# A change to a kernel

A Trainium2 kernel in raw Bass. Each change is traced through the code before it is run; then its result is given, and at the end why.

## The inputs

The reference program's inputs, by name, type and shape:

~~~text
x: float32 [6250, 128]
src: int32 [106250]
dst: int32 [106250]
edge_attr_20: float32 [106250, 20]
edge_weight: float32 [106250]
L0_gnn_W: float32 [128, 128]
L0_gnn_b: float32 [128]
L0_gnn_gamma: float32 [128]
L0_gnn_beta: float32 [128]
L1_gnn_W_in2f: float32 [128, 128]
L1_gnn_W_f1: float32 [128, 20]
L1_gnn_b_f1: float32 [128]
L1_gnn_W_f2: float32 [128, 128]
L1_gnn_b_f2: float32 [128]
L1_gnn_W_o1: float32 [128, 128]
L1_gnn_b_o1: float32 [128]
L1_gnn_W_o2: float32 [128, 128]
L1_gnn_b_o2: float32 [128]
L2_gnn_theta_w: float32 [4, 128, 128]
L2_gnn_theta_b: float32 [4, 128]
L2_gnn_phi_w: float32 [4, 128, 128]
L2_gnn_phi_b: float32 [4, 128]
L3_gnn_W1: float32 [128, 128]
L3_gnn_b1: float32 [128]
L3_gnn_W2: float32 [128, 128]
L3_gnn_b2: float32 [128]
~~~

## The kernel

This version passes the check below. Parts that the changes do not touch are left out, as marked.

~~~python
import concourse.bass as bass
from concourse import mybir
from contextlib import ExitStack
P = 128
N = 6250
E = 106250
F = 128
K_ATTR = 20
NT = -(-N // P)
N_PAD = NT * P
GROUP = 7
SIZES = [6] * 7 + [5, 2]
STARTS = [sum(SIZES[:g]) for g in range(len(SIZES))]
# ... lines 14 to 16 left out
HALF = 16
T = -(-E // (P * UNROLL)) * UNROLL
# ... lines 19 to 22 left out
SLOTS = 32
BUFS = 4
SPAN = BUFS * HALF
ROUNDS = T // SPAN
# ... lines 27 to 34 left out
ALPHA = 0.01
# ... lines 36 to 39 left out
LAYERS = 4
KA = QUAD * K_ATTR + 1
NW = 5 + 2 * LAYERS
COLS = 32
OWN = 28
BATCH = (COLS - OWN) * P
LAST = T // COLS - 1
# ... lines 47 to 51 left out
assert T % SPAN == 0 and SPAN == 2 * SLOTS
assert SPAN == 2 * COLS and COLS == SLOTS and PART * CHUNKS == NT and QUAD * CHUNKS <= OWN < COLS
assert ONE + N_PAD < 0x7F00 and BATCH % SPREAD == 0
assert sum(SIZES) == NT and max(SIZES) <= GROUP and T % BLOCK == 0 and E < E_PAD
def pieces(n, per):
    return [(t, min(per, n - t)) for t in range(0, n, per)]
def gnn_kernel(nc, x, src, dst, edge_attr, edge_weight, w0, b0, gamma, beta, w_in2f, w_f1, b_f1,
# ... lines 59 to 63 left out
    ds = bass.ds
    ctx = ExitStack()
    with ctx:
# ... lines 67 to 71 left out
        def sem(name, phase=True):
            s = ctx.enter_context(nc.semaphore(name))
            if phase:
                cleared.append(s)
            return s
# ... lines 77 to 84 left out
        table = dram("table", (N_PAD, F))
# ... lines 86 to 100 left out
        BASE = sb("BASE", [P, NT, F])
# ... lines 102 to 120 left out
        WORK = sb("WORK", [P, 4 * HALF * F])
        RUN = WORK[:, :].rearrange("p (b t f) -> p b t f", b=BUFS, t=HALF)
# ... lines 123 to 136 left out
        idx_max = sb("idx_max", [P, NT], i32)
# ... lines 138 to 155 left out
        NR = sb("NR", [P, 2, GROUP, F])
# ... lines 157 to 163 left out
        WT = sb("WT", [P, 2, F])
# ... lines 165 to 169 left out
        WE = sb("WE", [P, LAYERS, 2 * F])
        W12 = sb("W12", [P, 2, F])
        cols = sb("cols", [P, 6])
        rowb = sb("rowb", [1, 4 + 2 * LAYERS, F])
        bias_o2 = sb("bias_o2", [P, F])
        bias_g = sb("bias_g", [P, 2, F])
        bias_e = sb("bias_e", [P, LAYERS, F])
# ... lines 177 to 199 left out
        def gsl(g, first=0, n=None):
            a = STARTS[g] + first
# ... lines 202 to 220 left out
        stored = [sem(f"stored{i}") for i in range(BUFS)]
        zeroed = [sem(f"zeroed{i}") for i in range(2)]
        rows_in = [sem(f"rows_in{i}") for i in range(2)]
        fill_in = [sem(f"fill_in{i}") for i in range(2)]
        attr_in = [sem(f"attr_in{i}") for i in range(2)]
        acc_in = [sem(f"acc_in{i}") for i in range(2)]
        spread, compared = sem("spread"), sem("compared")
        attr_turned, attr_sb = sem("attr_turned"), sem("attr_sb")
        hidden, gelu_done, filtered = sem("hidden"), sem("gelu_done"), sem("filtered")
        expanded, messaged = sem("expanded"), sem("messaged")
        summed, totalled = sem("summed"), sem("totalled")
        held = {e.engine: sem(f"held_{n}") for n, e in (("sp", nc.sync), ("pool", nc.gpsimd))}
        based, bn_ready, bn_root, bn_done = sem("based"), sem("bn_ready"), sem("bn_root"), sem("bn_done")
        rows_used, var_ready, std_ready = sem("rows_used"), sem("var_ready"), sem("std_ready")
        norm_ready, feat_ready = sem("norm_ready"), sem("feat_ready")
        turned, turned_sb = sem("turned"), sem("turned_sb")
        projected, table_ready, evicted = sem("projected"), sem("table_ready"), sem("evicted")
        table_out = sem("table_out")
        agg_turned, agg_sb, agg_projected = sem("agg_turned"), sem("agg_sb"), sem("agg_projected")
        split, rest, split_mid, split_low = sem("split"), sem("rest"), sem("split_mid"), sem("split_low")
        keys_in = [sem(f"keys_in{i}") for i in range(2)]
        onehot, oh_used = sem("onehot"), sem("oh_used")
# ... lines 243 to 249 stand in the diff
        x_in = sem("x_in", phase=False)
        prepared = sem("prepared", phase=False)
# ... lines 252 to 258 stand in the diff
        def clear():
            with nc.Block() as block:
                @block.sync
                def _(sp):
                    sp.sem_clear(range(cleared[0].num, cleared[-1].num + 1))
        class Steps:
            def __init__(self, eng, s):
                self.eng, self.s, self.n = eng, s, 0
            def did(self, ins):
                self.n += 1
                return ins.then_inc(self.s, 1)
            def join(self):
                wait(self.eng, self.s, self.n)
            def then(self, ins):
                self.did(ins)
                self.join()
        with nc.Block() as block:
            @block.gpsimd
            def _(pool):
                pool.memset(SRC[:, 0:T], 0).then_inc(consts, 1)
                pool.memset(DP[:, 1:T + 1], N).then_inc(consts, 1)
                pool.memset(DP[:, 0:1], -1).then_inc(consts, 1)
                pool.memset(WEIGHT[:], 0.0).then_inc(consts, 1)
# ... lines 282 to 284 left out
                st.did(pool.iota(iota_pi[:], [[1, 1]], base=0, channel_multiplier=1))
                st.did(pool.iota(iota_i[:], [[1, P]], base=0, channel_multiplier=0))
                st.join()
                pool.affine_select(out=ident[:], in_=ones[:], compare_op=ALU.is_equal, fill=0.0,
                                   base=0, pattern=[[-1, P]], channel_multiplier=1)
                pool.affine_select(out=lower[:], in_=ones[:], compare_op=ALU.is_ge, fill=0.0,
                                   base=0, pattern=[[-1, P]], channel_multiplier=1)
                pool.affine_select(out=upper[:], in_=ones[:], compare_op=ALU.is_ge, fill=0.0,
                                   base=0, pattern=[[1, P]], channel_multiplier=-1)
# ... lines 294 to 325 left out
            def _(act):
# ... lines 327 to 333 left out
                load(raw[:, 5:5 + LAYERS, :], theta_w.rearrange("l o i -> o l i"))
                load(raw[:, 5 + LAYERS:NW, :], phi_w.rearrange("l o i -> o l i"))
# ... lines 336 to 342 left out
                load(rowb[:, 4:4 + LAYERS, :], theta_b.rearrange("(a l) n -> a l n", a=1))
                load(rowb[:, 4 + LAYERS:, :], phi_b.rearrange("(a l) n -> a l n", a=1))
                act.wait_ge(loads_a, n)
        clear()
        with nc.Block() as block:
            @block.tensor
            def _(pe):
# ... lines 350 to 355 left out
                for l in range(LAYERS):
                    for k, first in ((4 + l, True), (4 + LAYERS + l, False)):
                        m = nc.tensor.matmul(bank(5)[:, l * F:(l + 1) * F], ones[0:1, :], rowb[:, k, :],
                                             start=first, stop=not first)
# ... lines 360 to 370 left out
            def _(act):
                for k in range(NW):
                    act.wait_ge(pe_done, k + 1)
                    p = bank(k % 4)[:, 0:F]
                    if k < 2:
                        last = act.copy(WT[:, k, :], p)
                    elif k in (2, 4):
                        g, lin = (WF2G, WF2L) if k == 2 else (WO2G, WO2L)
                        act.activation(g[:], p, ACT.Copy, scale=SMU_G)
                        last = act.activation(lin[:], p, ACT.Copy, scale=ALPHA)
                    elif k == 3:
                        last = act.copy(WO1[:], p)
                    else:
                        which, l = divmod(k - 5, LAYERS)
                        last = act.copy(WE[:, l, 0:F] if which == 0 else BASE[:, l, :], p)
                    last.then_inc(cp_done, 1)
# ... lines 387 to 389 left out
                act.copy(bias_e[:, :, :].rearrange("p a b -> p (a b)"), bank(5))
# ... lines 391 to 394 left out
                act.activation(cols[:, 5:6], cols[:, 4:5], ACT.Copy, scale=SMU_S)
            @block.gpsimd
            def _(pool):
# ... lines 398 to 402 left out
                pool.affine_select(out=G[:, 0, :], in_=ones[:], compare_op=ALU.is_equal, fill=0.0,
                                   base=1, pattern=[[-1, P]], channel_multiplier=1)
                pool.affine_select(out=G[:, 1, :], in_=ones[:], compare_op=ALU.is_ge, fill=0.0,
                                   base=1 - P, pattern=[[-1, P]], channel_multiplier=1)
# ... lines 407 to 412 left out
            def _(dve):
# ... lines 414 to 448 left out
                dve.tensor_tensor(WE[:, :, F:2 * F], BASE[:, 0:LAYERS, :], WE[:, :, 0:F], ALU.subtract)
# ... lines 450 to 484 left out
        def node_norm(act, g):
# ... lines 486 to 490 left out
            for t in range(n):
                i = act.activation(FE[:, s, t, :], X[:, STARTS[g] + t, :], ACT.Relu,
                                   bias=norm[:, s, 2, t:t + 1], scale=norm[:, s, 1, t:t + 1])
# ... lines 494 to 505 left out
        def store_table(sp):
            for g in range(NG):
                sp.wait_ge(table_ready, g + 1)
                sp.dma_start(group_rows(table, g), TBL[:, gsl(g), :]).then_inc(table_out, 16)
# ... lines 510 to 512 left out
        with nc.Block() as block:
            @block.vector
            def _(dve):
                st = Steps(dve, order_v)
                le, tile, upto, last, first, has, root, node = (tmpn[:, k, :] for k in range(8))
# ... lines 518 to 568 left out
                st.then(dve.tensor_copy(first, bank(7)[:, 0:NT]))
                dve.tensor_tensor(deg[:], last_pad[:, 1:NT + 1], first, ALU.subtract).then_inc(cp_done, 1)
# ... lines 571 to 585 left out
                st.then(dve.tensor_single_scalar(last, last_pad[:, 1:NT + 1], -1.0, ALU.add))
# ... lines 587 to 589 left out
                for o, row in ((idx_sum, ROW_SUM), (idx_max, ROW_MAX)):
                    st.then(dve.tensor_single_scalar(le, last, -float(row), ALU.add))
# ... lines 592 to 595 left out
                st.then(dve.tensor_tensor(le, first, node, ALU.subtract))
# ... lines 597 to 646 left out
            def _(act):
# ... lines 648 to 669 left out
                for g in range(NG):
                    h = HT[:, STARTS[g] * P:(STARTS[g] + SIZES[g]) * P]
                    act.activation(h, h, ACT.Identity, bias=bnp[:, 6:7], scale=bnp[:, 4:5])\
# ... lines 673 to 676 left out
            def _(pool):
                pool.iota(KEYS_I, [[P, NT], [0, SPREAD]], base=ONE, channel_multiplier=1)
                pool.wait_ge(blocks_ready, 1)
                pool.wait_ge(blocks_out, 32)
                for k, tiles in enumerate(splits):
# ... lines 682 to 685 left out
                    total.rows[k] += 16 * len(tiles)
            @block.sync
            def _(sp):
# ... lines 689 to 707 left out
                for k in range(ACCS):
                    rows = acc_dram[k].rearrange("(p t) f -> p (t f)", p=P)
                    for a, w in pieces((NT + 1) * F, HALF * F):
                        store(rows[:, a:a + w], zeros[:, 0:w])
                rows = carry_rows[0].rearrange("(p t) f -> p (t f)", p=P)
                for a, w in pieces((NT + 1) * F, HALF * F):
                    store(rows[:, a:a + w], zeros[:, 0:w])
                sp.wait_ge(src_sb, 3 * TB)
                rows = src_keys.rearrange("(t p) -> t p", p=P)
                store(rows[0:T // P * P, :].rearrange("(b t) p -> t b p", t=P), keyt[:, 0:T // P, :])
                store(rows[T // P * P:T, :], keyt[0:T % P, T // P, :])
                for k in range(2):
                    rows = src_rows[k, :].rearrange("(t p) -> t p", p=P)
                    full = T // P
                    store(rows[0:full * P, :].rearrange("(b t) p -> t b p", t=P), srct[:, k, 0:full, :])
                    store(rows[full * P:T, :], srct[0:T - full * P, k, full, :])
# ... lines 724 to 728 left out
        def run_ends(pool, index, g):
            wait(pool, rows_used, g - 1)
            for t in range(SIZES[g]):
                k = STARTS[g] + t
                pool.indirect_dma_start(NR[:, g % 2, t, :], None, run_rows,
                                        table_row(run_rows, index[:, k:k + 1])).then_inc(rows_landed[g % 2], 16)
        def whole_rows(dve, st, g, base, index, back):
            s = g % 2
            if "table" in back:
                dve.wait_ge(tbl_back[g], 16)
            if "x" in back:
                dve.wait_ge(x_back[g], 16)
            dve.wait_ge(rows_landed[s], base[s] + 16 * sum(SIZES[s:g + 1:2]))
            dve.wait_ge(carry_in[g], 16)
            rows = NR[:, s, 0:SIZES[g], :]
            st.then(dve.tensor_tensor(rows, rows, CARRY[:, gsl(g), :], ALU.max if index is idx_max else ALU.add))
        def update(block, index, base, post, norm_x, weights, finish, before, scatter=False, save=False, back=()):
            on_v, on_a = finish
            lag = 2 if norm_x else 1
# ... lines 748 to 757 left out
            def _(pool):
                before["pool"](pool)
                for g in range(NG):
                    run_ends(pool, index, g)
                    if g == 0:
                        before["carry_out"](pool)
                    if scatter and g > lag:
                        firsts_out(pool, g - lag - 1)
                if scatter:
                    for g in range(NG - lag - 1, NG):
                        firsts_out(pool, g)
                before["carry_clear"](pool)
                if scatter:
                    pool.wait_ge(firsts, 16 * NT)
            @block.vector
            def _(dve):
                st = Steps(dve, order_v)
                before["dve"](dve, st)
                def front(g):
                    s = g % 2
                    whole_rows(dve, st, g, base, index, back)
                    if not norm_x:
                        wait(dve, turned, g - 1)
                    post(dve, st, g, s).then_inc(rows_used, 1)
                    dve.wait_ge(rows_used, g + 1)
                    if norm_x:
# ... lines 784 to 792 left out
            def _(act):
                before["act"](act)
                def rows(g):
# ... lines 796 to 798 left out
                if norm_x:
                    for g in range(NG + 2):
# ... lines 801 to 804 left out
                        if g >= 2:
                            rows(g - 2)
                else:
                    for g in range(NG):
                        copy_turned(act, g, 0)
                        rows(g)
            @block.tensor
            def _(pe):
                before["pe"](pe)
                for g in range(NG):
                    pe.wait_ge(feat_ready if norm_x else rows_used, g + 1)
                    wait(pe, turned_sb, g)
                    turn_features(pe, g, 0).then_inc(turned, 1)
                    pe.wait_ge(turned_sb, g + 1)
                    wait(pe, table_ready, g - 1 if len(weights) == 1 else g)
                    if on_v is not None and on_a is not None:
                        wait(pe, based, g)
                    for k, weight in enumerate(weights):
                        for t in range(SIZES[g]):
                            first = 2 + 2 * (k if len(weights) > 1 else g % 2)
                            m = nc.tensor.matmul(bank(first + t // 4)[:, t % 4 * F:(t % 4 + 1) * F],
                                                 FT[:, g % 2, t * P:(t + 1) * P], weight,
                                                 start=True, stop=True)
                    m.then_inc(projected, 1)
            @block.sync
            def _(sp):
                before["sp"](sp)
                if save:
                    for g in range(NG):
                        save_x(sp, g, rows_used)
                store_table(sp)
# ... lines 836 to 845 stand in the diff
            carry_dram = carry_rows[1 if maximum else 0]
            tail = ((0, 8), (8, 4), (12, 4))
            stored_all = [16 * ROUNDS] * (BUFS - 1) + [16 * (ROUNDS - 1 + len(tail))]
            def rest_banks(g):
                return products(g, 2 * (g % 3))
            def pool_part(pool):
                def body(it, first=False):
                    for j in range(SPAN):
                        b, k = j // HALF, j % HALF
                        if k == 0:
                            c = it * BUFS + b
                            hold(pool, staged, c + 1)
                            hold(pool, stored[b], it * 16)
                            hold(pool, reduced, (c - 1) * HALF)
                        if j % COLS >= OWN and not (first and j < COLS):
                            continue
                        pool.indirect_dma_start(RUN[:, b, k, :], None, table,
                                                table_row(table, stage[:, b, k:k + 1]))\
                            .then_inc(landed[j % SLOTS], 16)
                body(0, first=True)
                pool.addr_align(256, max_nops=8)
                with pool.Fori(1, ROUNDS) as it:
                    body(it)
# ... lines 869 to 874 left out
            def carry_clear(pool):
# ... lines 876 to 879 left out
                hold(pool, patched, pbase + 32)
            def act_part(act):
                def indices(c, b):
                    wait(act, reduced, (c - BUFS + 1) * HALF)
                    act.copy(stage[:, b, :], SRCF[:, ds(c * HALF, HALF)]).then_inc(staged, 1)
# ... lines 885 to 888 left out
                def mixed(it, first=False, last=False):
                    for h in range(1 if first else 0, 2):
                        c = it * BUFS + 2 * h + 2
                        more = not (last and h == 1)
# ... lines 893 to 909 left out
                mixed(0, first=True)
                act.addr_align(256, max_nops=8)
                with act.Fori(1, ROUNDS - 1) as it:
                    mixed(it)
                mixed(ROUNDS - 1, last=True)
            def dve_part(dve, st):
                dve.memset(unset[:], neutral_value)
                st.then(dve.memset(RUN[:, BUFS - 1, HALF - 1, :], neutral_value))
                if fill:
# ... lines 919 to 932 left out
                            i = dve.tensor_tensor(PIECES[2][:, gsl(g - 1, t, n), :], ps,
                                                  PIECES[1][:, gsl(g - 1, t, n), :], ALU.subtract)
                        i.then_inc(split_low, 1)
                def one_hot(it, h, c):
                    n = (it * 2 + h) * CHUNKS + c
                    if c == 0:
                        dve.wait_ge(keys_in[1 - h], it * 16 + 16)
                    wait(dve, oh_used, n - 1)
                    shape = [P, PART, BATCH // SPREAD, SPREAD]
                    dve.tensor_tensor(OHOT[:, (h * CHUNKS + c) % 2, :, :].rearrange("p k (a e) -> p k a e", e=SPREAD),
                                      EKEYS[:, 1 - h, :].rearrange("p (a e) -> p a e", e=SPREAD).unsqueeze(1)
                                      .to_broadcast(shape),
                                      keys(c).unsqueeze(2).to_broadcast(shape),
                                      ALU.is_equal).then_inc(onehot, 1)
                def body(it, first=False, last=False):
                    for j in range(SPAN):
                        b, k = j // HALF, j % HALF
                        h, slot = j // COLS, j % COLS
                        t = it * SPAN + j
                        row = RUN[:, b, k, :]
                        if slot >= OWN and not (first and h == 0):
                            if slot == OWN:
# ... lines 955 to 974 stand in the diff
                                          (CONT_R if maximum else CONT)[:, 1:P],
                                          ALU.add if maximum else ALU.mult))
                dve.tensor_tensor_scan(carry_t[:, 1, :], (CHAIN_R if maximum else CHAIN)[:],
                                       carry_t[:, 0, :], neutral_value, op0, op1).then_inc(cp_done, 1)
                dve.wait_ge(pe_done, 2)
                dve.tensor_copy(carried[:], bank(1)[:, 0:P]).then_inc(cp_done, 1)
                if fill:
                    st.then(dve.memset(AF[:], 1.0))
            def pe_part(pe):
                def turn_rows(m, h):
                    pe.wait_ge(e_copied, m)
                    pe.wait_ge(reduced, (m - 1) * COLS + 1)
                    for q in range(COLS - OWN):
                        i = nc.tensor.transpose(bank(4 + h)[:, q * P:(q + 1) * P], TOT[:, h, q * P:(q + 1) * P],
                                                ident[:])
                    i.then_inc(e_turned, 1)
                def gather_rows(m, h, first=False):
                    for c in range(CHUNKS):
                        pe.wait_ge(onehot, (m - 1) * CHUNKS + c + 1)
                        for k in range(PART):
                            for n in range(3):
                                i = nc.tensor.matmul(bank(2 + h)[:, 0:BATCH], PIECES[n][:, c * PART + k, :],
# ... lines 997 to 1000 left out
                        if c == 0 and not first:
# ... lines 1002 to 1004 left out
                gather_rows(1, 1, first=True)
                pe.addr_align(256, max_nops=8)
                with pe.Fori(1, ROUNDS) as it:
# ... lines 1008 to 1011 left out
                nc.tensor.transpose(bank(0)[:, 0:P], RUN[:, BUFS - 1, HALF - 1, :], ident[:]).then_inc(pe_done, 1)
# ... lines 1013 to 1015 left out
            def sp_part(sp):
                def store(c, b, first, n):
                    hold(sp, reduced, c * HALF + first + n)
                    sp.dma_start(run_view[:, ds((c * HALF + first) * F, n * F)],
                                 RUN[:, b, first:first + n, :].rearrange("p t f -> p (t f)")).then_inc(stored[b], 16)
                def load_keys(m, h):
                    hold(sp, onehot, (m - 2) * CHUNKS)
                    sp.dma_start(EKEYS_I[:, h, :], src_keys[ds((m * COLS + OWN) * P, BATCH)]
                                 .rearrange("(a n) -> a n", a=1).to_broadcast([P, BATCH])).then_inc(keys_in[h], 16)
                def restore(g):
                    if "table" in back:
                        sp.dma_start(TBL[:, gsl(g), :], group_rows(table, g)).then_inc(tbl_back[g], 16)
                    if "x" in back:
                        sp.dma_start(X[:, gsl(g), :], group_rows(x_rows, g)).then_inc(x_back[g], 16)
                def body(it, last=False):
                    for b in range(BUFS):
                        c = it * BUFS + b
                        if b % 2 == 1 and not last:
                            load_keys(it * 2 + b // 2 + 2, b // 2)
                        if fill:
                            hold(sp, reduced, c * HALF + HALF // 2)
                            sp.dma_start(fill_view[:, ds(c * HALF * F, HALF * F)], blank)\
                                .then_inc(zeroed[b % 2], 16)
                        if last and b == BUFS - 1:
                            for first, n in tail:
                                store(c, b, first, n)
                        else:
                            store(c, b, 0, HALF)
                load_keys(1, 1)
                if fill:
                    sp.wait_ge(blanked, 1)
                body(0)
                sp.addr_align(256, max_nops=8)
                with sp.Fori(1, ROUNDS - 1) as it:
                    body(it)
                body(ROUNDS - 1, last=True)
                if back:
                    sp.wait_ge(oh_used, LAST * CHUNKS)
                    restore(0)
                hold(sp, patched, pbase + 16)
                for g in range(NG):
                    sp.dma_start(CARRY[:, gsl(g), :], group_rows(carry_dram, g)).then_inc(carry_in[g], 16)
                    if g > 0:
                        restore(g)
                for b in range(BUFS):
                    sp.wait_ge(stored[b], stored_all[b])
                    if fill:
                        sp.wait_ge(zeroed[b % 2], 16 * ITERS)
            return {"pool": pool_part, "act": act_part, "dve": dve_part, "pe": pe_part, "sp": sp_part,
                    "carry_out": carry_out, "carry_clear": carry_clear}
        def layer(maximum, index, post, norm_x, weights, finish, times=0, runs=1, scatter=False,
                  back=(), save=False):
            before = passing(maximum, times, total.patches + times * 32, scatter, back)
            base = [total.rows[s] + times * 16 * sum(SIZES[s::2]) for s in range(2)]
# ... lines 1070 to 1077 stand in the diff
        def post_gcn(bias):
            def post(dve, st, g, s):
                rows = NR[:, s, 0:SIZES[g], :]
                st.then(dve.tensor_tensor(rows, rows, TBL[:, gsl(g), :], ALU.add))
                st.then(dve.tensor_tensor(rows, rows, per_node(g), ALU.mult))
                if bias is None:
                    return dve.scalar_tensor_tensor(X[:, gsl(g), :], rows, 0.0, X[:, gsl(g), :],
                                                    ALU.max, ALU.add)
                return dve.tensor_tensor(FE[:, s, 0:SIZES[g], :], rows,
                                         bias_g[:, bias, :].unsqueeze(1).to_broadcast([P, SIZES[g], F]), ALU.add)
            return post
        def per_node(g):
            return dinv[:, gsl(g)].unsqueeze(2).to_broadcast([P, SIZES[g], F])
        def products(g, b=None):
            b = 2 + 2 * (g % 2) if b is None else b
            for t, n in pieces(SIZES[g], 4):
                yield t, n, bank(b + t // 4)[:, 0:n * F].rearrange("p (t f) -> p t f", f=F)
        def plain_rows(act, g):
            for t, n, ps in products(g):
                i = act.copy(TBL[:, gsl(g, t, n), :], ps)
            i.then_inc(table_ready, 1)
        def gcn_rows(dve, g):
            for t, n, ps in products(g):
                i = dve.tensor_tensor(TBL[:, gsl(g, t, n), :], ps,
                                      dinv[:, gsl(g, t, n)].unsqueeze(2).to_broadcast([P, n, F]), ALU.mult)
            i.then_inc(table_ready, 1)
        def edgeconv_rows(bias, theta_bank=2, phi_bank=4):
            def on_v(dve, g):
                for t, n, ps in products(g, phi_bank):
                    i = dve.tensor_tensor(BASE[:, gsl(g, t, n), :], ps,
                                          bias.unsqueeze(1).to_broadcast([P, n, F]), ALU.add)
                i.then_inc(based, 1)
            def on_a(act, g):
                for t, n, ps in products(g, theta_bank):
                    i = act.copy(TBL[:, gsl(g, t, n), :], ps)
                i.then_inc(table_ready, 1)
            return on_v, on_a
        layer(False, idx_sum, post_gcn(None), True, [WT[:, 1, :]], (None, plain_rows), scatter=True,
              back=("table", "x"))
        QI = UNROLL // QUAD
        attr_view = attr_pad.rearrange("(p t) k -> p (t k)", t=T)
        with nc.Block() as block:
            @block.gpsimd
            def _(pool):
                pool.indirect_dma_start(HX[:, 2 * QUAD - 1, :], None, table,
                                        bass.IndirectOffsetOnAxis(first_dst[:].bitcast(u32), 0))\
                    .then_inc(patched, 16)
                def body(it):
                    for j in range(UNROLL):
                        h, a = j // HALF, j % ACCS
                        n = it * (16 * UNROLL // ACCS) + 16 * (j // ACCS)
                        hold(pool, added[a], n)
                        if j % QUAD == 0:
                            hold(pool, totalled, it * QI + j // QUAD + 1)
                        pool.indirect_dma_start(
                            acc_dram[a],
                            bass.IndirectOffsetOnAxis(stage[:, h, j % HALF:j % HALF + 1].bitcast(u32), 0),
                            TOT[:, j // QUAD % 2, a * F:(a + 1) * F], None, compute_op=ALU.add).then_inc(added[a], 16)
                body(0)
                with pool.Fori(1, ITERS) as it:
                    body(it)
# ... lines 1139 to 1141 left out
            def _(sp):
                def fill(c, h, part, used):
                    n = HALF // 2
                    hold(sp, expanded, used)
                    sp.dma_start(FILL[:, h, part * n:(part + 1) * n, :].rearrange("p t f -> p (t f)"),
                                 fill_view[:, ds((c * HALF + part * n) * F, n * F)]).then_inc(fill_in[h], 16)
                def body(it):
                    for h in range(2):
                        c = it * 2 + h
                        fill(c, h, 0, (c - 2) * HALF + HALF // 2)
                        hold(sp, attr_turned, (c - 1) * CQ)
                        sp.dma_start(AT[:, h, :, 0:KA - 1],
                                     attr_view[:, ds(c * HALF * K_ATTR, HALF * K_ATTR)]
                                     .rearrange("p (q k) -> p q k", q=CQ)).then_inc(attr_in[h], 16)
                        hold(sp, spread, (c - 1) * CQ)
                        sp.dma_start(SROW[:, h, :], src_rows[:, ds(c * HALF * P, HALF * P)])\
                            .then_inc(rows_in[h], 16)
                        fill(c, h, 1, (c - 1) * HALF)
                body(0)
                with sp.Fori(1, ITERS) as it:
                    body(it)
            @block.tensor
            def _(pe):
# ... lines 1165 to 1206 left out
                def body(it, first=False, last=False):
                    for q in range(QI):
                        if not last or q + 2 < QI:
                            turn(it, q + 2)
                            spread_src(it, q + 2)
                        if not last or q + 1 < QI:
                            hide(it, q + 1)
                        filters(it, q)
                        if not first or q > 0:
                            if q > 0:
                                sum_same(it, q - 1)
                            else:
                                sum_same(it - 1, QI - 1)
# ... lines 1220 to 1224 left out
                body(0, first=True)
                with pe.Fori(1, ITERS - 1) as it:
                    body(it)
                body(ITERS - 1, last=True)
                sum_same(ITERS - 1, QI - 1)
            @block.scalar
            def _(act):
# ... lines 1232 to 1236 left out
                def gelu(it, q):
# ... lines 1238 to 1240 left out
                    act.activation(GH[:, q % 2, :], bank(2 + q % 2), ACT.Gelu, scale=SMU_S)\
# ... lines 1242 to 1255 left out
                def body(it, first=False, last=False):
                    for q in range(QI):
                        if not last or q + 2 < QI:
                            copy_attr(it, q + 2)
                        if not last or q + 1 < QI:
                            gelu(it, q + 1)
                        if not first or q > 0:
                            if q > 0:
                                copy_totals(it, q - 1)
                            else:
                                copy_totals(it - 1, QI - 1)
                        indices(it, q)
# ... lines 1268 to 1270 left out
                body(0, first=True)
                with act.Fori(1, ITERS - 1) as it:
                    body(it)
                body(ITERS - 1, last=True)
                copy_totals(ITERS - 1, QI - 1)
            @block.vector
            def _(dve):
                dve.wait_ge(patched, total.patches + 16)
                def expand(it, q):
                    n = it * QI + q
                    h = q // CQ % 2
                    for j in range(QUAD):
# ... lines 1283 to 1287 left out
                        dve.scalar_tensor_tensor(HX[:, s, :], HX[:, s - 1 if s else 2 * QUAD - 1, :],
                                                 KEEP[:, ds(t, 1)], FILL[:, h, k, :], ALU.mult, ALU.add)\
# ... lines 1290 to 1293 left out
                        dve.scalar_tensor_tensor(SAME[:, q % 4, j, :],
                                                 bank(6 + q % 2)[:, j * P:(j + 1) * P], SRCF[:, ds(t, 1)],
                                                 lower[:], ALU.is_equal, ALU.mult,
                                                 accum_out=rank[:, q % 4, j:j + 1]).then_inc(compared, 1)
                def pick_firsts(it, q):
# ... lines 1299 to 1301 left out
                    dve.scalar_tensor_tensor(pick[:, q % 4, :], rank[:, q % 4, :], 1.0,
                                             SCAT[:, ds(n * QUAD, QUAD)], ALU.is_equal, ALU.mult)\
                        .then_inc(picked, 1)
                def message(it, q):
# ... lines 1306 to 1309 left out
                    for j in range(QUAD):
                        dve.scalar_tensor_tensor(MSG[:, q % 2, j, :],
                                                 bank(4 + q % 2)[:, j * F:(j + 1) * F],
                                                 WEIGHT[:, ds(n * QUAD + j, 1)], HX[:, q % 2 * QUAD + j, :],
                                                 ALU.mult, ALU.mult).then_inc(messaged, 1)
                def body(it, last=False):
                    for q in range(QI):
                        if not last or q + 1 < QI:
                            expand(it, q + 1)
                        message(it, q)
                        if not last or q + 1 < QI:
                            pick_firsts(it, q + 1)
                expand(0, 0)
                pick_firsts(0, 0)
                body(0)
                with dve.Fori(1, ITERS - 1) as it:
                    body(it)
                body(ITERS - 1, last=True)
        clear()
        total.patches += 16
        def post_edgeconv(onto_x):
            def post(dve, st, g, s):
                rows = NR[:, s, 0:SIZES[g], :]
                st.then(dve.tensor_tensor(rows, rows, BASE[:, gsl(g), :], ALU.add))
                if onto_x:
                    return dve.scalar_tensor_tensor(X[:, gsl(g), :], rows, 0.0, X[:, gsl(g), :],
                                                    ALU.max, ALU.add)
                return dve.tensor_single_scalar(FE[:, s, 0:SIZES[g], :], rows, 0.0, ALU.max)
            return post
        WE_flat = WE[:, :, :].rearrange("p l f -> p (l f)")
        bias_flat = bias_e[:, :, :].rearrange("p l f -> p (l f)")
        gelu_part = G[:, :, :]
        linear_part = TOT[:, :, :].rearrange("p a (b f) -> p (a b) f", f=F)
        on_v, on_a = edgeconv_rows(bias_e[:, 0, :], 6, 0)
        with nc.Block() as block:
            @block.gpsimd
            def _(pool):
                pool.iota(KEYS_I, [[P, NT], [0, SPREAD]], base=ONE, channel_multiplier=1)
            @block.sync
            def _(sp):
                def table_rows(g):
                    save_x(sp, g, var_ready)
                    sp.wait_ge(table_ready, g + 1)
                    sp.dma_start(group_rows(table, g), TBL[:, gsl(g), :]).then_inc(table_out, 16)
                for g in range(NG):
                    s = g % 2
                    wait(sp, agg_turned, g - 1)
                    for k in range(ACCS):
                        sp.dma_start(ACC[:, s, k, 0:SIZES[g], :], group_rows(acc_dram[k], g))\
                            .then_inc(acc_in[s], 16)
                    if g >= 4:
                        table_rows(g - 4)
                for g in range(NG - 4, NG):
                    table_rows(g)
                sp.wait_ge(table_out, 16 * NG)
                sp.wait_ge(x_saved, 16 * NG)
            @block.vector
# ... lines 1367 to 1397 left out
            def _(pe):
                for g in range(NG + 2):
# ... lines 1400 to 1416 left out
                    if g >= 2:
# ... lines 1418 to 1420 left out
                        for k, first in enumerate((6, 0)):
                            for t in range(SIZES[b]):
                                m = nc.tensor.matmul(bank(first + t // 4)[:, t % 4 * F:(t % 4 + 1) * F],
                                                     FT[:, b % 2, t * P:(t + 1) * P],
                                                     WE[:, 0, k * F:(k + 1) * F], start=True, stop=True)
# ... lines 1426 to 1433 left out
                        m.then_inc(agg_projected, 1)
            @block.scalar
            def _(act):
                for g in range(NG + 2):
                    s = g % 2
                    if g < NG:
                        act.wait_ge(agg_turned, g + 1)
                        for t, n in pieces(SIZES[g], 4):
                            i = act.copy(NR[:, s, t:t + n, :].rearrange("p t f -> p (t f)"),
                                         bank(t // 4)[:, 0:n * P])
                        i.then_inc(agg_sb, 1)
                    if g >= 2:
                        copy_turned(act, g - 2, 6)
                    if g < NG:
                        act.wait_ge(hidden, g + 1)
                        for t, n in pieces(SIZES[g], 4):
                            ps = bank(2 + t // 4)[:, 0:n * P].rearrange("p (t f) -> p t f", f=P)
                            act.activation(gelu_part[:, t:t + n, :], ps, ACT.Gelu, bias=cols[:, 5:6], scale=SMU_S)
                            i = act.activation(linear_part[:, t:t + n, :], ps, ACT.Identity, bias=cols[:, 4:5])
                        i.then_inc(gelu_done, 1)
                    if g >= 2:
                        act.wait_ge(projected, g - 1)
                        on_a(act, g - 2)
                    if 1 <= g <= NG:
                        node_norm(act, g - 1)
        clear()
        with nc.Fori(0, LAYERS - 1) as l:
            layer(True, idx_max, post_edgeconv(False), False,
                  [WE_flat[:, ds((2 * l + 2 + k) * F, F)] for k in range(2)],
                  edgeconv_rows(bias_flat[:, ds((l + 1) * F, F)]), times=l, runs=LAYERS - 1)
        layer(True, idx_max, post_edgeconv(True), True, [W12[:, 0, :]], (gcn_rows, None), back=("x",), save=True)
        layer(False, idx_sum, post_gcn(0), False, [W12[:, 1, :]], (gcn_rows, None), back=("table",))
        last = passing(False, 0, total.patches, back=("table", "x"))
        base = list(total.rows)
        with nc.Block() as block:
            @block.gpsimd
            def _(pool):
                last["pool"](pool)
                for g in range(NG):
                    run_ends(pool, idx_sum, g)
                    if g == 0:
                        last["carry_out"](pool)
            @block.vector
            def _(dve):
                st = Steps(dve, order_v)
                last["dve"](dve, st)
                for g in range(NG):
                    s = g % 2
                    rows = NR[:, s, 0:SIZES[g], :]
                    whole_rows(dve, st, g, base, idx_sum, ("table", "x"))
                    st.then(dve.tensor_tensor(rows, rows, TBL[:, gsl(g), :], ALU.add))
                    st.then(dve.tensor_tensor(rows, rows, per_node(g), ALU.mult))
                    st.then(dve.tensor_tensor(rows, rows, bias_g[:, 1, :].unsqueeze(1)
                                              .to_broadcast([P, SIZES[g], F]), ALU.add))
                    dve.tensor_tensor(X[:, gsl(g), :], X[:, gsl(g), :], rows, ALU.add).then_inc(rows_used, 1)
            @block.scalar
            def _(act):
                last["act"](act)
            @block.tensor
            def _(pe):
                last["pe"](pe)
            @block.sync
            def _(sp):
                last["sp"](sp)
# ... lines 1498 to 1521 left out
~~~

## The check

Each version is built for the chip and then run in the instruction-level simulator with its race detector on. The run must end, and the outputs must be finite and agree with the reference within bounds. A version can fail by a data race, a semaphore race, a deadlock, NaN or inf, wrong values, a read of memory that it has not written, or a refusal by the build. The simulator fills memory that was never written with NaN and refuses most reads of bytes that still belong to an earlier tile.

## Change 1, to the kernel above

~~~diff
--- before.py
+++ after.py
@@ -243,7 +243,7 @@
         e_copied, e_turned = sem("e_copied"), sem("e_turned")
         x_saved = sem("x_saved")
         x_back, tbl_back, carry_in = ([sem(f"{n}{g}") for g in range(NG)] for n in ("x_back", "tbl_back", "carry_in"))
-        landed = [sem(f"landed{i}", phase=False) for i in range(SLOTS)]
+        landed = [sem(f"landed{i}") for i in range(SLOTS)]
         rows_landed = [sem(f"rows_landed{i}", phase=False) for i in range(2)]
         patched = sem("patched", phase=False)
         firsts = sem("firsts", phase=False)
@@ -252,7 +252,6 @@
         added = [sem(f"added{k}", phase=False) for k in range(ACCS)]
         assert cleared[-1].num - cleared[0].num + 1 == len(cleared)
         class Total:
-            gathers = [0] * SLOTS
             rows = [0, 0]
             patches = 0
         total = Total()
@@ -836,10 +835,7 @@
                 sp.wait_ge(table_out, 16 * NG)
                 if save:
                     sp.wait_ge(x_saved, 16 * NG)
-        def turns(k):
-            return T // COLS if k < OWN else 1
         def passing(maximum, times, pbase, fill=False, back=()):
-            base = [total.gathers[k] + times * (16 * turns(k)) for k in range(SLOTS)]
             scale = RESET if maximum else KEEP
             op0, op1 = (ALU.add, ALU.max) if maximum else (ALU.mult, ALU.add)
             neutral_value = -BIG if maximum else 0.0
@@ -955,20 +951,17 @@
                                 dve.wait_ge(e_turned, it * 2 + h)
                             row = bank(4 + h)[:, (slot - OWN) * P:(slot - OWN + 1) * P]
                         elif slot >= OWN:
-                            dve.wait_ge(landed[slot], base[slot] + 16)
+                            dve.wait_ge(landed[slot], 16)
                         else:
-                            dve.wait_ge(landed[slot], base[slot] + it * 32 + 16 * (h + 1))
+                            dve.wait_ge(landed[slot], it * 32 + 16 * (h + 1))
                         wait(dve, reduced, t)
                         bp, kp = (b, k - 1) if k else ((b - 1) % BUFS, HALF - 1)
-                        dve.scalar_tensor_tensor(RUN[:, b, k, :], RUN[:, bp, kp, :], scale[:, ds(t, 1)],
+                        dve.scalar_tensor_tensor(RUN[:, b, k, :], RUN[:, bp, kp, :], scale[:, t:t + 1],
                                                  row, op0, op1).then_inc(reduced, 1)
                         if slot < QUAD * CHUNKS and slot % QUAD == QUAD - 1 and not (last and h == 1):
                             one_hot(it, h, slot // QUAD)
-                body(0, first=True)
-                dve.addr_align(256, max_nops=8)
-                with dve.Fori(1, ROUNDS - 1) as it:
-                    body(it)
-                body(ROUNDS - 1, last=True)
+                for it in range(ROUNDS):
+                    body(it, first=it == 0, last=it == ROUNDS - 1)
                 st.then(dve.memset(carry_t[:, 0, :], neutral_value))
                 dve.wait_ge(pe_done, 1)
                 st.then(dve.tensor_tensor(carry_t[:, 0, 1:P], bank(0)[:, 0:P - 1],
@@ -1070,8 +1063,6 @@
             with nc.Block() as block:
                 update(block, index, base, post, norm_x, weights, finish, before, scatter, save, back)
             clear()
-            for k in range(SLOTS):
-                total.gathers[k] += runs * 16 * turns(k)
             total.patches += runs * 32
             for s in range(2):
                 total.rows[s] += runs * 16 * sum(SIZES[s::2])
~~~

### Trace

1. The diff, hunk by hunk.
 a. The 32 `landed` semaphores lose `phase=False`, so `sem()` appends them to `cleared`.
 b. `Total.gathers` goes.
 c. `turns` and the `base` list inside `passing` go.
 d. The DVE waits on `landed[slot]` drop `base[slot]`. `scale[:, ds(t, 1)]` becomes `scale[:, t:t + 1]`, and the DVE `Fori` with its `addr_align` becomes a Python loop over ROUNDS.
 e. `layer` stops adding to `total.gathers`.
No buffer, bank, shape or DMA is altered.

2. Contiguity of the clear. `assert cleared[-1].num - cleared[0].num + 1 == len(cleared)` must hold.
 - The allocation order shows `x_back, tbl_back, carry_in`, then `landed`, and only afterwards the `phase=False` names `rows_landed`, `patched`, `firsts`, `x_in`, `prepared`, `added`.
 - The old range ended at the last `carry_in`. The new one ends at `landed[31]`, the next 32 allocations. If allocation is consecutive, as the old assert required, both sides grow by 32.
 - None of the persistent semaphores falls into the range: `rows_landed[0]` comes after `landed[31]`.
The total number of semaphores is unchanged, so the 256 limit is not approached any closer.

3. Sizes. E/P = 106250/128 = 830.08. T must be a multiple of SPAN = 4*16 = 64. The unseen UNROLL fixes T; if it is 32 or 64, T = 832 and ROUNDS = 13. SLOTS = COLS = 32 and OWN = 28.

4. Increments per pass. In `body(it)` on Pool, j runs over 0..63, and `if j % COLS >= OWN and not (first and j < COLS): continue` skips slots 28..31 except in the first half of trip 0.
 - Slots 0..27 get two gathers a trip, +32. After 13 trips they hold 416 = 16 * 26, where T//COLS = 26.
 - Slots 28..31 get one gather, 16.
This agrees with the removed `turns`: 26 turns for k < OWN, else 1.

5. Waits per pass with zero at the start.
 - Trip 0: h = 0, slot 0 waits 16; h = 1 waits 32. Slot 28, h = 0 waits 16.
 - Trip 6: h = 0 waits 192+16 = 208. Twelve earlier gathers on the slot give 192, and this is the thirteenth.
 - Trip 12: h = 1 waits 384+32 = 416, the last gather.
Every value equals the full count up to the gather that filled the row, provided the semaphore starts at 0.

6. Does each pass start at 0?
 - `layer` calls `clear()` directly after its block. The edge-filter block and the following aggregation block also end in `clear()`.
 - The printed blocks that run gathers through `landed` are those of `layer` and the final `last["pool"]`. The final one follows the layer with `post_gcn(0)`, which ended in `clear()`.
 - Inside `nc.Fori(0, LAYERS - 1)` each of the 3 trips contains its own block and its own `clear()`. The second trip therefore starts at 0, and the register-valued `times=l` is rightly absent from the new waits.
 - Before the first layer nothing printed increments `landed`.
Left-out lines could name `landed`, but no printed line suggests it.

7. Could an increment still be in flight when SP clears? The Trainium skill's DMA page says only the full 16 means all data have landed, and that intermediate counts say nothing. The DVE waits for the final count on every slot (416 or 16) before its last steps, so every increment has arrived before DVE leaves the block. The clear stands in its own `nc.Block()`, after the block where DVE waited, as for `stored`, `keys_in` and `carry_in`. Could SP reach the clear before DVE's last wait? SP waits on `stored[b]`, which needs `reduced` through the last tail, and those steps follow the `landed` waits in DVE's order. `patched` and the table stores also stand behind the whole reduction. The next pass's gathers are issued in a later block. No increment or wait is left unordered with the clear, if a block's end joins the engines as every other cleared semaphore needs.

8. These semaphores are raised by Pool's indirect DMAs, while `rows_landed` and `patched`, also raised by Pool's indirect DMAs, stay `phase=False`. Is a clear of such a semaphore disallowed? The Trainium skill's DMA rules say to dedicate one semaphore, have it 0 at first DMA use and wait for multiples of 16. Clearing to 0 between passes and waiting for 16n meets that text. The DMA page does not say whether a Pool-queue semaphore may be reset. This remains the weakest point.

9. Two gathers on one slot at once?
 - Pool holds `reduced` at `(c - 1) * HALF` before chunk c. Chunks c-1 and c may then be in flight, at most 32 gathers, each on its own slot.
 - The same slot recurs two chunks later, after its earlier row has been reduced.
So a wait is not met by a mix of increments.

10. The unrolled DVE loop.
 - `it` is an integer 0..12, with `first` only at 0 and `last` only at 12, just as the old prologue, loop and epilogue had it.
 - `t = it * 64 + j` runs 0..831, and `scale[:, t:t + 1]` is the same [P,1] pointer scalar as `ds(t, 1)`.
 - `wait(dve, reduced, t)` has integers, as in the old `body(0)` and `body(ROUNDS - 1)`.
 - `one_hot` at trip 6, h = 0, c = 0: n = 12 * CHUNKS, wait on `keys_in[1]` for 112. Key load m = 1 precedes the loop and one load per trip follows, so seven loads have been asked for. It matches.
 - `one_hot` is skipped only at `last and h == 1`, as before.
 - `row` from `bank(4 + h)` still waits `e_turned` at `it * 2 + h`.

11. Removed names. `turns` and `gathers` have no other printed use, and `passing` no longer reads its `times` there. A passed but unused argument is harmless. `base` in `update` is the `rows` list built in `layer`, and `base` before the last block is `list(total.rows)`; neither is the removed list. The other engines keep their own loops, each independent of DVE's. DVE's code grows by roughly eleven trips of 64 reductions per pass, which costs fetch time but moves no value.

12. Weighing. Counts, start values and loop trips agree. The riskiest new access is the clear of `landed` against the last gather's increments; DVE's final waits of 416 and 16 inside the preceding block close it. What stays open is whether resetting Pool-DMA semaphores draws an objection; a semaphore race would be the form. The forecast is that the version passes.

Verdict before the run: it passes the check (chance of passing: 66 in 100).

### Result

The version deadlocked.

~~~text
DeadlockException: Deadlock detected!
simulate(): machine quiescent with 40 timeline(s) still parked — deadlock:
  core 0 I-10679: parked on Pool's wait for descriptor-ring space: semaphore 231 is at 16 and must reach 32, the software DGE's count for a DMA issued earlier. If it was cleared without a dma_reset, or decremented other than by inc_swdge_sem(mode="sub"), Pool hangs here on hardware too.
  core 0 I-11350: parked on SemWait { wait: SyncWait { sync_type: semaphore, id: 228, ant_name: Some("landed25"), wait_mode: sem_ge_imm, wait_value: Some(64), wait_reg: None }, receive_overhead_ns: 11 }
  core 0 I-13957: parked on SemWait { wait: SyncWait { sync_type: semaphore, id: 172, ant_name: Some("oh_used"), wait_mode: sem_ge_reg, wait_value: None, wait_reg: Some("Activation_tmp_13953") }, receive_overhead_ns: 4 }
  core 0 I-14419: parked on SemWait { wait: SyncWait { sync_type: semaphore, id: 171, ant_name: Some("onehot"), wait_mode: sem_ge_reg, wait_value: None, wait_reg: Some("PE_tmp_14416") }, receive_overhead_ns: 29 }
[cut]
~~~

## Why change 1 failed

Another version passed the same check. Against the failing version (the hunks that bear on the fault; 2 others are left out):

~~~diff
--- before.py
+++ after.py
@@ -243,7 +243,7 @@
         e_copied, e_turned = sem("e_copied"), sem("e_turned")
         x_saved = sem("x_saved")
         x_back, tbl_back, carry_in = ([sem(f"{n}{g}") for g in range(NG)] for n in ("x_back", "tbl_back", "carry_in"))
-        landed = [sem(f"landed{i}") for i in range(SLOTS)]
+        landed = [sem(f"landed{i}", phase=False) for i in range(SLOTS)]
         rows_landed = [sem(f"rows_landed{i}", phase=False) for i in range(2)]
         patched = sem("patched", phase=False)
         firsts = sem("firsts", phase=False)
@@ -252,6 +252,7 @@
         added = [sem(f"added{k}", phase=False) for k in range(ACCS)]
         assert cleared[-1].num - cleared[0].num + 1 == len(cleared)
         class Total:
+            gathers = [0] * SLOTS
             rows = [0, 0]
             patches = 0
         total = Total()
@@ -835,7 +836,10 @@
                 sp.wait_ge(table_out, 16 * NG)
                 if save:
                     sp.wait_ge(x_saved, 16 * NG)
-        def passing(maximum, times, pbase, fill=False, back=()):
+        def turns(k):
+            return T // COLS if k < OWN else 1
+        def passing(maximum, pbase, fill=False, back=()):
+            base = list(total.gathers)
             scale = RESET if maximum else KEEP
             op0, op1 = (ALU.add, ALU.max) if maximum else (ALU.mult, ALU.add)
             neutral_value = -BIG if maximum else 0.0
@@ -951,9 +955,9 @@
                                 dve.wait_ge(e_turned, it * 2 + h)
                             row = bank(4 + h)[:, (slot - OWN) * P:(slot - OWN + 1) * P]
                         elif slot >= OWN:
-                            dve.wait_ge(landed[slot], 16)
+                            dve.wait_ge(landed[slot], base[slot] + 16)
                         else:
-                            dve.wait_ge(landed[slot], it * 32 + 16 * (h + 1))
+                            dve.wait_ge(landed[slot], base[slot] + it * 32 + 16 * (h + 1))
                         wait(dve, reduced, t)
                         bp, kp = (b, k - 1) if k else ((b - 1) % BUFS, HALF - 1)
                         dve.scalar_tensor_tensor(RUN[:, b, k, :], RUN[:, bp, kp, :], scale[:, t:t + 1],
@@ -1056,16 +1060,17 @@
                         sp.wait_ge(zeroed[b % 2], 16 * ITERS)
             return {"pool": pool_part, "act": act_part, "dve": dve_part, "pe": pe_part, "sp": sp_part,
                     "carry_out": carry_out, "carry_clear": carry_clear}
-        def layer(maximum, index, post, norm_x, weights, finish, times=0, runs=1, scatter=False,
-                  back=(), save=False):
-            before = passing(maximum, times, total.patches + times * 32, scatter, back)
-            base = [total.rows[s] + times * 16 * sum(SIZES[s::2]) for s in range(2)]
+        def layer(maximum, index, post, norm_x, weights, finish, scatter=False, back=(), save=False):
+            before = passing(maximum, total.patches, scatter, back)
+            base = list(total.rows)
             with nc.Block() as block:
                 update(block, index, base, post, norm_x, weights, finish, before, scatter, save, back)
             clear()
-            total.patches += runs * 32
+            for k in range(SLOTS):
+                total.gathers[k] += 16 * turns(k)
+            total.patches += 32
             for s in range(2):
-                total.rows[s] += runs * 16 * sum(SIZES[s::2])
+                total.rows[s] += 16 * sum(SIZES[s::2])
         def post_gcn(bias):
             def post(dve, st, g, s):
                 rows = NR[:, s, 0:SIZES[g], :]
~~~

The first hunk of change 1 put `landed` into `cleared`, so `clear()` runs `sp.sem_clear(...)` on semaphores raised only by Pool's `indirect_dma_start(...).then_inc(landed[j % SLOTS], 16)`. Pool's software DGE keeps its own count for each such semaphore and waits on it for ring space; a clear without `dma_reset` leaves that count behind. This rule comes from the message.

`landed25` is id 228, so consecutive ids make 231 `landed28`. It gets one gather a pass: 16 in the first, cleared to 0, 16 in the second. The software count is then 32, hence "is at 16 and must reach 32", for ever. The stop is likely in the second pass. Pool issues no more; the wait for `landed25` at 64 is trip 1, h = 1 (32 + 32). The `onehot` and `oh_used` waits likely starve behind it. Why 231 was the semaphore waited on is not shown.

The repair restores `phase=False`, `gathers`, `turns` and `base`, so counts never fall: a cure. It also drops `times` and `runs`, which the original had when it passed. The message says Pool "hangs here on hardware too". The chip is not run.

The trace in hindsight. Step 8 reached the place and let it go: "Clearing to 0 between passes and waiting for 16n meets that text." It tested only the kernel's own waits and assumed that nobody else keeps a count of `landed`. The DMA page's rule is 0 at first use and multiples of 16.

The printed code gave the sign: `rows_landed`, `patched` and `added`, each raised by Pool's `indirect_dma_start`, are all `phase=False`, the first two with running totals in `Total`, while the cleared `stored`, `keys_in` and `carry_in` are raised from `sp.dma_start`. Step 7 compared `landed` with those three without noting the different issuer. Its ordering of increments and clear is not contradicted, but does not answer the ring count.

Step 12 left the reset of Pool-DMA semaphores open but named a semaphore race as the form of an objection and forecast a pass; it came as a deadlock.

Step 11 says code grows by about eleven trips; three bodies became thirteen, so ten. The unrolled DVE loop stays in the passing version and is not the cause.

To carry over. When a change lets a semaphore raised by Pool-issued DMAs be cleared between phases, check that the software DGE's running count is reset too, not only that the kernel's waits agree after zero. Compare which engine issues the DMAs behind the semaphores already cleared.
